# A change to a kernel

A Trainium2 kernel in raw Bass. Each change is traced through the code before it is run; then its result is given, and at the end why.

## The inputs

The reference program's inputs, by name, type and shape:

~~~text
x: float32 [8, 256, 128]
ctx_768: float32 [8, 512, 96]
mask_BxS2_bf1: bool [8, 512]
g_xattn: float32 [4]
g_ffn: float32 [4]
L0_xattn_Wq: float32 [128, 128]
L0_xattn_bq: float32 [128]
L0_xattn_Wk: float32 [96, 128]
L0_xattn_bk: float32 [128]
L0_xattn_Wv: float32 [96, 128]
L0_xattn_bv: float32 [128]
L0_xattn_Wo: float32 [128, 128]
L0_xattn_bo: float32 [128]
L0_ffn_W_exp: float32 [128, 512]
L0_ffn_b_exp: float32 [512]
L0_ffn_up_weights: float32 [9, 256, 2, 2]
L0_ffn_up_bias: float32 [512]
L0_ffn_down_weights: float32 [9, 256, 2, 2]
L0_ffn_W_con: float32 [512, 128]
L0_ffn_b_con: float32 [128]
L0_ffn_down_bias: float32 [128]
L1_xattn_Wq: float32 [128, 1024]
L1_xattn_Wk: float32 [96, 1024]
L1_xattn_Wv: float32 [96, 1024]
L1_xattn_Wo: float32 [1024, 128]
L1_xattn_bo: float32 [128]
L1_xattn_q_down: float32 [128, 32]
L1_xattn_q_up: float32 [32, 1024]
L1_xattn_q_alpha: float32 [1]
L1_xattn_k_down: float32 [96, 32]
L1_xattn_k_up: float32 [32, 1024]
L1_xattn_k_alpha: float32 [1]
L1_xattn_v_down: float32 [96, 32]
L1_xattn_v_up: float32 [32, 1024]
L1_xattn_v_alpha: float32 [1]
L1_xattn_o_down: float32 [1024, 32]
L1_xattn_o_up: float32 [32, 128]
L1_xattn_o_alpha: float32 [1]
L1_xattn_Wk_ipa: float32 [96, 1024]
L1_xattn_Wv_ipa: float32 [96, 1024]
L1_ffn_w_router: float32 [128, 8]
L1_ffn_w_up: float32 [7, 128, 512]
L1_ffn_w_gate: float32 [7, 128, 512]
L1_ffn_w_down: float32 [7, 512, 128]
L1_ffn_ws_up: float32 [128, 512]
L1_ffn_ws_gate: float32 [128, 512]
L1_ffn_ws_down: float32 [512, 128]
L2_xattn_Wq: float32 [128, 1024]
L2_xattn_Wk: float32 [96, 1024]
L2_xattn_Wv: float32 [96, 1024]
L2_xattn_Wo: float32 [1024, 128]
L2_xattn_bo: float32 [128]
L2_ffn_col_emb: float32 [16, 128]
L2_ffn_gate_w1: float32 [128, 64]
L2_ffn_gate_b1: float32 [64]
L2_ffn_gate_w2: float32 [64, 16]
L2_ffn_gate_b2: float32 [16]
L2_ffn_W_cols: float32 [16, 128, 32]
L2_ffn_b_cols: float32 [16, 32]
L2_ffn_proj_w: float32 [512, 128]
L2_ffn_proj_b: float32 [128]
L2_ffn_ln_g: float32 [128]
L2_ffn_ln_b: float32 [128]
L3_xattn_Wq: float32 [128, 128]
L3_xattn_Wk: float32 [96, 128]
L3_xattn_Wv: float32 [96, 128]
L3_xattn_Wo: float32 [128, 128]
L3_ffn_Wr: float32 [128, 8]
L3_ffn_br: float32 [8]
L3_ffn_W_up: float32 [4, 128, 341]
L3_ffn_b_up: float32 [4, 341]
L3_ffn_W_down: float32 [8, 341, 128]
L3_ffn_b_down: float32 [8, 128]
~~~

## The kernel

This version passes the check below. Parts that the changes do not touch are left out, as marked.

~~~python
from contextlib import ExitStack
import numpy as np
import concourse.bass as bass
from concourse import mybir
ALU = mybir.AluOpType
ACT = mybir.ActivationFunctionType
AXX = mybir.AxisListType.X
F32 = mybir.dt.float32
F16 = mybir.dt.float16
BF16 = mybir.dt.bfloat16
U8 = mybir.dt.uint8
U32 = mybir.dt.uint32
I32 = mybir.dt.int32
P = 128
B, SQ, D = 8, 256, 128
SK, DC = 512, 96
QT = SQ // P
KC = SK // P
NT = B * QT
HEADS = 16
HG = 4
NG = HEADS // HG
EPS = 1e-5
CLAMP = 10000.0
IPA = 4
RANK = 32
HIDE_ROW, HIDE_KEY = 30000.0, -30000.0
W_SCALE = 64.0
SHIFT_K = 64.0
MASK_Q, MASK_K = 60000.0, 60000.0
SEMAPHORES = []
def alloc(nc, ctx, name):
    def sb(n, shape, dt=F32):
        return ctx.enter_context(nc.sbuf_tensor(f"{name}_{n}", shape, dt))
    def ps(n, shape, dt=F32):
        return ctx.enter_context(nc.psum_tensor(f"{name}_{n}", shape, dt))
    def sem(n):
        SEMAPHORES.append(nc.alloc_semaphore(f"{name}_{n}"))
        return SEMAPHORES[-1]
# ... lines 40 to 50 left out
    def __init__(self, name, clip, bias, mask, out_bias, gate, opening_fill, step_fill):
        self.opening_fill, self.step_fill = opening_fill, step_fill
        self.name, self.clip, self.bias, self.mask, self.out_bias, self.gate = name, clip, bias, mask, out_bias, gate
        self.dh = D // HEADS
        self.scale = self.dh ** -0.5
        self.shift_k = MASK_K if mask else 1.0
        self.turns = {}
        for key in self.bank_order():
            self.turns[key] = len(self.turns)
# ... lines 60 to 80 left out
def narrow_attention(nc, sh, dram, res, const, folding=None):
    x_res, gates = res
    ident, identh, ones, eps, dense = const
# ... lines 84 to 86 left out
        sb, ps, sem = alloc(nc, ctx, sh.name)
# ... lines 88 to 95 left out
        xn, xnT = sb("xn", [P, QT, D]), sb("xnT", [P, SQ])
# ... lines 97 to 110 left out
        bank = ps("bank", [P, 512])
        loaded, preset, stats_ready, rstd_ready = sem("loaded"), sem("preset"), sem("stats_ready"), sem("rstd_ready")
        zeroed = sem("zeroed")
# ... lines 114 to 130 left out
        block = ctx.enter_context(nc.Block())
        loads = [(wk[0:DC, :], dram["Wk"]), (wv[0:DC, :], dram["Wv"])]
# ... lines 133 to 473 left out
PAIRS = HEADS // 2
# ... lines 475 to 479 left out
    def __init__(self, name, ipa, gate):
        self.name, self.ipa, self.gate = name, ipa, gate
        self.scale = 64 ** -0.5
        self.keys = SK - IPA if ipa else SK
        self.turns, self.hi_turns = {}, {}
        for n in self.steps():
            for key in self.mid_uses(n) + self.end_uses(n):
                self.turns[key] = len(self.turns)
                if key[0] in ("K", "Q", "XT"):
                    self.hi_turns[key] = len(self.hi_turns)
# ... lines 490 to 503 left out
        b, at = divmod(n, PAIRS)
# ... lines 505 to 510 left out
        if at in (3, 4) and 0 <= b - 1 < B:
# ... lines 512 to 515 left out
def wide_attention(nc, sh, dram, res, const):
    x_res, gates = res
    ident, identh, ones, eps = const
    ipa = sh.ipa
    inner = HEADS * 64
    with ExitStack() as ctx:
        sb, ps, sem = alloc(nc, ctx, sh.name)
# ... lines 523 to 525 left out
        wq_pair, wk_pair, wv_pair = ([sb(f"{n}_{part}", [P, inner], F16) for part in ("hi", "lo")]
                                     for n in ("wq", "wk", "wv"))
# ... lines 528 to 530 left out
        ctx_hi, ctx_lo = ([sb(f"ctx_{part}{i}", [P, SK], F16) for i in range(2)] for part in ("hi", "lo"))
        stats, mv = sb("stats", [P, NT, 6]), sb("mv", [P, NT, 2])
        lnv, rstd = sb("lnv", [P, NT]), sb("rstd", [P, NT])
        xn = sb("xn", [P, QT, D])
        xnT_hi, xnT_lo = sb("xnT_hi", [P, SQ], F16), sb("xnT_lo", [P, SQ], F16)
        k_hi, k_lo = ([sb(f"k_{part}{i}", [P, SK], F16) for i in range(8)] for part in ("hi", "lo"))
        q_hi, q_lo = ([sb(f"q_{part}{i}", [P, 2, SQ], F16) for i in range(4)] for part in ("hi", "lo"))
# ... lines 538 to 573 left out
        hi_ready = sem("hi_ready")
# ... lines 575 to 594 left out
        block = ctx.enter_context(nc.Block())
        loads = [(wk[0:DC, :], dram["Wk"]), (wq[:, :], dram["Wq"]), (wv[0:DC, :], dram["Wv"]),
                 (tail[:, :], dram["tail"]), (sel_sum[:, :, :], dram["sel_sum"]), (sel_r[:, :, :], dram["sel_r"]),
                 (wo[:, :, :], dram["Wo"].rearrange("(i p) n -> p i n", p=P)), (bo[:, :], dram["bo"].unsqueeze(0))]
# ... lines 599 to 919 left out
        def _(dve):
# ... lines 921 to 1004 left out
            if ipa:
# ... lines 1006 to 1024 left out
                for hh in range(2):
                    src = setup_ps(4 + hh)[:, 0:PAIRS * B * IPA].rearrange("p (i b t) -> p b i t", i=PAIRS, b=B)
                    dst = sel_w[:, :, :].rearrange("p b (i h t) -> p b i h t", i=PAIRS, h=2)
# ... lines 1028 to 1030 left out
                for hh in range(2):
                    for i in range(2):
                        dst = g_all[:, 8 * i:8 * i + 8, :].rearrange("p (a h) n -> p a h n", h=2)
# ... lines 1034 to 1039 left out
            for n in sh.steps():
# ... lines 1041 to 1046 left out
                    take(key)
                if at == 6 and 1 <= b + 2 < B:
                    normalise(b + 2)
                if ipa and at == 6 and 0 <= b < B:
# ... lines 1051 to 1057 stand in the diff
        stats, mv = sb("stats", [P, NT, 6]), sb("mv", [P, NT, 2])
        lnv, rstd = sb("lnv", [P, NT]), sb("rstd", [P, NT])
        turned = [ps(f"turned{i}", [P, 4, P]) for i in range(2)]
        loaded = sem("loaded")
# ... lines 1062 to 1064 left out
        turned_ready = sem("turned_ready")
        xnT_ready = sem("xnT_ready")
        with nc.Block() as block:
            @block.sync
# ... lines 1069 to 1074 stand in the diff
            def _(dve):
                for t in range(NT):
                    ins = dve.bn_stats(stats[:, t, :], x_res[:, t, :])
                ins.then_inc(stats_ready, 1)
                dve.wait_ge(stats_ready, 1)
                for t in range(NT):
                    ins = dve.bn_aggr(mv[:, t, :], stats[:, t, :])
                ins.then_inc(stats_ready, 1)
                dve.wait_ge(rstd_ready, 2)
                for t in range(NT):
                    ins = dve.tensor_scalar(xn[:, t, :], x_res[:, t, :], mv[:, t, 0:1], rstd[:, t:t + 1],
                                            ALU.subtract, ALU.mult)
                    if t % 4 == 3:
                        ins.then_inc(xn_ready, 1)
            @block.scalar
            def _(act):
                act.wait_ge(stats_ready, 2)
                act.activation(lnv[:, :], mv[:, :, 1], ACT.Ln, bias=eps[:, 0:1]).then_inc(rstd_ready, 1)
                act.wait_ge(rstd_ready, 1)
                act.activation(rstd[:, :], lnv[:, :], ACT.Exp, scale=-0.5).then_inc(rstd_ready, 1)
                for k in range(NT // 4):
                    act.wait_ge(turned_ready, k + 1)
                    act.copy(xnT[:, k * 512:(k + 1) * 512], turned[k % 2][:, :, :].rearrange("p t n -> p (t n)"))\
                       .then_inc(xnT_ready, 1)
            @block.tensor
            def _(pe):
                for k in range(NT // 4):
                    pe.wait_ge(xn_ready, k + 1)
                    if k >= 2:
                        pe.wait_ge(xnT_ready, k - 1)
                    for t in range(4):
                        ins = pe.transpose(turned[k % 2][:, t, :], xn[:, 4 * k + t, :], ident[:, :])
                    ins.then_inc(turned_ready, 1)
TB = 512
TT = TB // P
def mlp(nc, name, x_res, xnT, ones, func, jobs, scale=1.0):
    split = isinstance(xnT, tuple)
# ... lines 1112 to 1115 left out
    with ExitStack() as ctx:
        sb, ps, sem = alloc(nc, ctx, name + "m")
        chunks = max(len(j["up"]) for j in jobs)
        hid = [[sb(f"hid{i}_{c}", [P, TB]) for c in range(chunks)] for i in range(2)]
        sg = [sb(f"sg{i}", [P, TB]) for i in range(2)] if gated else None
        up_ps = [ps(f"up{i}", [P, TB]) for i in range(2)]
        gate_ps = [ps(f"gate{i}", [P, TB]) for i in range(2)] if gated else None
        down_ps = [ps(f"down{i}", [P, TT, D]) for i in range(2)]
        up_ready = sem("up_ready")
        sg_ready = sem("sg_ready")
# ... lines 1126 to 1232 left out
    hidden, stages = 512, 9
    matrix_ops, row_ops = 2 * 9 * 6, 9 * 6
    def __init__(self, nc, ctx, name, w):
        sb, _, sem = alloc(nc, ctx, name)
        hidden, stages = self.hidden, self.stages
        self.w = w
        self.w_exp, self.w_conT, self.b_exp = sb("w_exp", [P, hidden]), sb("w_conT", [P, hidden]), sb("b_exp", [1, hidden])
        self.up_bias, self.rows = sb("up_bias", [1, hidden]), sb("rows", [1, 2, D])
        self.up, self.down = sb("up", [P, stages, 1024]), sb("down", [P, stages, 1024])
        self.t = sb("t", [P, 4, hidden // 2])
        self.t_row = sb("t_row", [1, 4, hidden // 2])
        self.loaded = sem("loaded")
        self.matrix_step, self.row_step = sem("matrix_step"), sem("row_step")
    def load(self, act):
        w = self.w
        loads = [(self.w_exp[:, :], w["W_exp"]), (self.w_conT[:, :], w["W_conT"]), (self.b_exp[:, :], w["b_exp"].unsqueeze(0)),
                 (self.up_bias[:, :], w["up_bias"].unsqueeze(0)), (self.rows[:, 0, :], w["b_con"].unsqueeze(0)),
                 (self.rows[:, 1, :], w["down_bias"].unsqueeze(0))]
        for dst, src in ((self.up, w["up_weights"]), (self.down, w["down_weights"])):
            for n in range(self.stages):
                loads.append((dst[:, n, :], src[n].rearrange("k o i -> (k o i)").partition_broadcast(P)))
        for dst, src in loads:
# ... lines 1255 to 1259 left out
        first, second = divmod(which, 2)
        part = [t[:, i, :].rearrange("p (b s) -> p b s", s=n) for i in range(4)]
# ... lines 1262 to 1271 left out
        ins = eng.tensor_tensor(v[:, :, second, :], part[2 * second], part[2 * second + 1], ALU.add)
# ... lines 1273 to 1289 left out
def butterfly_ffn(nc, name, x_res, gates, const, ready):
    ident, _, _, _, ones, _ = const
    with ExitStack() as ctx:
        sb, ps, sem = alloc(nc, ctx, name)
        xn, xnT = sb("xn", [P, NT, D]), sb("xnT", [P, NT * P])
# ... lines 1295 to 1297 left out
        with ExitStack() as c2:
            _, ps, sem = alloc(nc, c2, name + "b")
            turned, column = ps("turned", [P, 4, D]), ps("column", [P, 4])
            turned_ready = sem("turned_ready")
            with nc.Block() as block:
                @block.vector
                def _(dve):
                    dve.wait_ge(turned_ready, 1)
                    dve.tensor_copy(w_con[:, :, :], turned[:, :, :])
                    dve.tensor_copy(bias[:, :], column[:, :])
                @block.tensor
                def _(pe):
                    for c in range(4):
                        at = slice(c * P, (c + 1) * P)
                        pe.matmul(column[:, c:c + 1], ready.b_exp[0:1, at], ones[0:1, 0:1], start=True, stop=False)
                        pe.matmul(column[:, c:c + 1], ready.up_bias[0:1, at], ones[0:1, 0:1], start=False, stop=True)
                    for c in range(4):
                        ins = pe.transpose(turned[:, c, :], ready.w_conT[:, c * P:(c + 1) * P], ident[:, :])
                    ins.then_inc(turned_ready, 1)
# ... lines 1317 to 1398 stand in the diff
    hidden = cols * neurons
    with ExitStack() as ctx:
        sb, ps, sem = alloc(nc, ctx, name)
        xn, xnT = sb("xn", [P, NT, D]), sb("xnT", [P, NT * P])
# ... lines 1403 to 1407 left out
        iota = sb("iota", [P, cols])
        weight = sb("weight", [P, NT, cols])
# ... lines 1410 to 1417 left out
        with ExitStack() as c2:
            sb2, ps, sem = alloc(nc, c2, name + "r")
# ... lines 1420 to 1425 left out
            gate_ps, sim_ps, ce_ps = ps("gate_ps", [P, NT, cols]), ps("sim_ps", [P, NT, cols]), ps("ce_ps", [P, cols])
            step, reci = sem("step"), sem("reci")
            act_step = sem("act_step")
            hg_ready, hg_done = sem("hg_ready"), sem("hg_done")
            gate_ready, ce_ready, sim_ready = sem("gate_ready"), sem("ce_ready"), sem("sim_ready")
# ... lines 1431 to 1451 left out
                def _(act):
                    act.wait_ge(step, 4)
                    act.activation(norm[:, :], n2[:, :], ACT.Sqrt)
                    act.activation(ce_n[:, :], ce_n[:, :], ACT.Sqrt).then_inc(act_step, 1)
                    for k in range(4):
                        act.wait_ge(hg_ready, k + 1)
                        act.activation(hg[:, k * 512:(k + 1) * 512], hg_ps[k % 2][:, :], ACT.Gelu, bias=b1[:, 0:1])\
                           .then_inc(hg_done, 1)
                    act.wait_ge(gate_ready, 1)
                    act.activation(sig[:, :, :], gate_ps[:, :, :], ACT.Sigmoid).then_inc(act_step, 1)
                    act.wait_ge(step, 11)
                    act.activation(e[:, :, :], z[:, :, :], ACT.Exp).then_inc(act_step, 1)
                @block.vector
                def _(dve):
                    def over(a):
                        return a[:, :].unsqueeze(2).broadcast_to([P, NT, cols])
# ... lines 1468 to 1516 left out
            up_ready = sem("up_ready")
# ... lines 1518 to 1520 left out
            hT_ready = sem("hT_ready")
            y_ready = sem("y_ready")
            y_done = sem("y_done")
            step, rstd_ready = sem("step"), sem("rstd_ready")
# ... lines 1525 to 1558 left out
                    def hidden_values(t):
                        act.wait_ge(up_ready, t + 1)
                        act.activation(hc[t % 2][:, :, :], up_ps[t % 2][:, :].rearrange("p (c n) -> p c n", c=cols), ACT.Gelu)\
                           .then_inc(hc_ready, 1)
# ... lines 1563 to 1610 left out
def choice_ffn(nc, name, x_res, gates, const, io, w):
    ident, _, _, _, ones, _ = const
# ... lines 1613 to 1616 left out
    with ExitStack() as ctx:
        sb, ps, sem = alloc(nc, ctx, name)
        xn, xnT = sb("xn", [P, NT, D]), sb("xnT", [P, NT * P])
        wr, br = sb("wr", [P, experts]), sb("br", [1, experts])
        wu, bu = sb("wu", [P, groups, width]), sb("bu", [P, 3, groups])
        wu_hi, wu_lo = sb("wu_hi", [P, groups, width], F16), sb("wu_lo", [P, groups, width], F16)
        x_hi, x_lo = sb("x_hi", [P, NT * P], F16), sb("x_lo", [P, NT * P], F16)
        wd, bd = sb("wd", [P, experts, 3, D]), sb("bd", [1, experts, D])
        same, before, masks = sb("same", [P, P]), sb("before", [P, P]), sb("masks", [P, rounds * tries], U32)
        weight = sb("weight", [P, experts, NT])
        loads = [(wr[:, :], w["Wr"]), (br[:, :], w["br"].unsqueeze(0)), (wu[:, :, :], w["W_up"].rearrange("g p f -> p g f")),
                 (bd[:, :, :], w["b_down"].unsqueeze(0)), (same[:, :], io["c_same"]), (before[:, :], io["c_before"]),
                 (masks[:, :], io["c_masks"])]
        for c, (at, n) in enumerate(spans):
# ... lines 1631 to 1633 left out
        with ExitStack() as c2:
            sb2, ps, sem = alloc(nc, c2, name + "r")
            logits, turned = ps("logits", [P, NT, experts]), ps("turned", [P, P])
# ... lines 1637 to 1647 left out
            step, e_ready, late = sem("step"), sem("e_ready"), sem("late")
# ... lines 1649 to 1651 left out
            hi_ready = sem("hi_ready")
            with nc.Block() as block:
                @block.gpsimd
                def _(pool):
                    pool.wait_ge(hi_ready, 1)
                    pool.tensor_tensor(x_lo[:, :], xnT[:, :], x_hi[:, :], ALU.subtract)
# ... lines 1658 to 1674 left out
                def _(act):
                    act.copy(x_hi[:, :], xnT[:, :]).then_inc(hi_ready, 1)
                    act.activation(wu_hi[:, :, :], wu[:, :, :], ACT.Copy, scale=W_SCALE).then_inc(hi_ready, 1)
                    act.wait_ge(step, 2)
                    act.activation(e[:, :, :], z[:, :, :], ACT.Exp).then_inc(e_ready, 1)
                @block.vector
                def _(dve):
                    def over(a):
                        return a[:, :].unsqueeze(2).broadcast_to([P, NT, experts])
# ... lines 1684 to 1698 left out
                    with dve.Fori(0, rounds) as i:
# ... lines 1700 to 1712 left out
                        dve.tensor_reduce(least_f, held[:, :], AXX, ALU.max).then_inc(settled, 1)
                    dve.wait_ge(settled, rounds + 1)
                    dve.tensor_scalar(gt[:, :], p[:, :], least_f, None, ALU.is_gt, ALU.add, accum_out=n_gt[:, :]).then_inc(step, 1)
                    dve.tensor_scalar(eq[:, :], p[:, :], least_f, None, ALU.is_equal, ALU.add, accum_out=n_eq[:, :]).then_inc(step, 1)
                    dve.wait_ge(step, 7)
                    dve.tensor_tensor_scan(rank[:, :], ones[:, 0:P], eq[:, :], 0.0, ALU.mult, ALU.add).then_inc(step, 1)
                    dve.wait_ge(pe_step, 3)
                    dve.tensor_scalar(kept[:, :], count_ps[:, 1:2], -1.0, float(chosen), ALU.mult, ALU.add).then_inc(step, 1)
                    dve.wait_ge(step, 9)
                    dve.tensor_tensor(room[:, :], kept[:, :], count_ps[:, 2:3], ALU.subtract).then_inc(step, 1)
# ... lines 1723 to 1726 left out
                    dve.tensor_tensor(rank[:, :], over_it[:, :], gt[:, :], ALU.add).then_inc(late, 1)
# ... lines 1728 to 1732 left out
        jobs = []
        for g in range(groups):
            up = [((wu_hi[:, g, at:at + n], wu_lo[:, g, at:at + n]), None, bu[0:n, c, g:g + 1], n) for c, (at, n) in enumerate(spans)]
            jobs.append({"up": up, "down": [([wd[0:n, e, c, :] for c, (_, n) in enumerate(spans)], [bd[0:1, e, :]],
                                             weight[:, e, :]) for e in (2 * g, 2 * g + 1)]})
        mlp(nc, name, x_res, (x_hi, x_lo), ones, ACT.Silu, jobs, scale=1.0 / W_SCALE)
def program(nc, io, layers):
    SEMAPHORES.clear()
    with ExitStack() as ctx:
        sb, ps, sem = alloc(nc, ctx, "top")
        x_res = sb("x_res", [P, NT, D])
        gates = sb("gates", [P, 8])
        gates_in = sb("gates_in", [P, 8])
        ident, bsel, ones = sb("ident", [P, P]), sb("bsel", [P, P]), sb("ones", [P, SK])
        identb, identh = sb("identb", [P, P], BF16), sb("identh", [P, P], F16)
        cvec, eps = sb("cvec", [P, 2]), sb("eps", [P, 1])
# ... lines 1749 to 1756 stand in the diff
                for dst, src in ((x_res[:, :, :], io["x"].rearrange("b (t p) d -> p (b t) d", p=P)),
                                 (gates_in[:, 0:4], io["g_xattn"].partition_broadcast(P)),
                                 (gates_in[:, 4:8], io["g_ffn"].partition_broadcast(P)),
# ... lines 1760 to 1762 left out
                    sp.dma_start(dst, src).then_inc(loaded, 16)
                for name in ("L0x", "L3x"):
                    for what in "kq":
                        rows = io[f"scratch_{name}_{what}"].rearrange("(h s d) n -> s h d n", h=HEADS, s=4)[3]
                        tail = io[f"c_{name}_{what}_tail"].unsqueeze(0).broadcast_to(list(rows.shape))
                        sp.dma_start(rows, tail).then_inc(stored, 16)
# ... lines 1769 to 1774 stand in the diff
                act.activation(gates[:, :], gates_in[:, :], ACT.Tanh).then_inc(ready, 1)
            @block.vector
# ... lines 1777 to 1782 stand in the diff
                dve.tensor_copy(mask_f[:, :], mask_in[:, :]).then_inc(ready, 1)
                dve.wait_ge(ready, 2)
                dve.tensor_scalar(mask_h[:, :], mask_f[:, :], 1.0, MASK_K, ALU.subtract, ALU.mult).then_inc(ready, 2)
        const = (ident, identb, cvec, bsel, ones, eps)
# ... lines 1787 to 1830 left out
        with nc.Block() as block:
            @block.sync
            def _(sp):
                sp.dma_start(io["out"].rearrange("b (t p) d -> p (b t) d", p=P), x_res[:, :, :]).then_inc(stored, 16)
                sp.wait_ge(stored, 16)
def constants():
    row = np.arange(P)
    ctx_tail = {}
    for n, hidden in (("", 0), ("_ipa", IPA)):
# ... lines 1840 to 1856 left out
    for name, shift_k, mask_q in (("L0x", 1.0, 0.0), ("L3x", MASK_K, MASK_Q)):
        tails[f"c_{name}_k_tail"] = np.zeros((8, SK), np.float16)
        tails[f"c_{name}_k_tail"][1:3] = shift_k
        tails[f"c_{name}_q_tail"] = np.zeros((8, SQ), np.float16)
# ... lines 1861 to 1866 stand in the diff
            "c_same": (row[:, None] % 8 == row % 8).astype(np.float32),
            "c_before": ((row[:, None] % 8 == row % 8) & (row[:, None] < row)).astype(np.float32),
            "c_masks": np.tile((np.arange(1, 8, dtype=np.uint32) << np.arange(27, -1, -3, dtype=np.uint32)[:, None])
# ... lines 1870 to 1872 left out
def kernel(**inputs):
# ... lines 1874 to 1881 left out
    for layer in ("L0", "L3"):
        heads = np.asarray(arrays.pop(f"{layer}_xattn_Wo")).reshape(2, 2, HG, D // HEADS, D)
        rows = np.zeros((HG, 4, D // HEADS, 2, D), np.float32)
        rows[:, 0:2] = heads.transpose(2, 1, 3, 0, 4)
        arrays[f"{layer}_xattn_Wo_rows"] = rows.reshape(P, 2, D)
    arrays["L0_ffn_W_conT"] = np.ascontiguousarray(np.asarray(arrays.pop("L0_ffn_W_con")).T)
    arrays["L3_ffn_b_upT"] = np.ascontiguousarray(np.asarray(arrays.pop("L3_ffn_b_up")).T)
    arrays |= constants()
# ... lines 1890 to 1895 stand in the diff
        io[f"scratch_{name}_q"] = nc.dram_tensor(f"scratch_{name}_q", (32 * HEADS, SQ), F16).ap()
    io["out"] = nc.dram_tensor("out_x", (B, SQ, D), F32, kind="ExternalOutput").ap()
    program(nc, io, LAYERS)
    result = run_bass_kernel_spmd(nc, [{f"in_{n}": a for n, a in arrays.items()}], core_ids=[0])
    return result.results[0]["out_x"]
~~~

## The check

Each version is built for the chip and then run in the instruction-level simulator with its race detector on. The run must end, and the outputs must be finite and agree with the reference within bounds. A version can fail by a data race, a semaphore race, a deadlock, NaN or inf, wrong values, a read of memory that it has not written, or a refusal by the build. The simulator fills memory that was never written with NaN and refuses most reads of bytes that still belong to an earlier tile.

## Change 1, to the kernel above

~~~diff
--- before.py
+++ after.py
@@ -1051,7 +1051,7 @@
                     small_softmax(b)
                 if at == 1 and 1 <= b <= B:
                     invert(b - 1)
-def layernorm_all(nc, name, x_res, xn, xnT, const, loads):
+def layernorm_all(nc, name, x_res, xn, xnT, const, loads, later=()):
     ident, _, _, _, _, eps = const
     with ExitStack() as ctx:
         sb, ps, sem = alloc(nc, ctx, name + "n")
@@ -1069,6 +1069,8 @@
             def _(sp):
                 for dst, src in loads:
                     sp.dma_start(dst, src).then_inc(loaded, 16)
+                for dst, src, arrived in later:
+                    sp.dma_start(dst, src).then_inc(arrived, 16)
                 if loads:
                     sp.wait_ge(loaded, 16 * len(loads))
             @block.vector
@@ -1317,82 +1319,312 @@
         mlp(nc, name, x_res, xnT, ones, ACT.Gelu, [{
             "up": [(ready.w_exp[:, c * P:(c + 1) * P], None, bias[:, c:c + 1], P) for c in range(4)],
             "down": [([w_con[:, c, :] for c in range(4)], [ready.rows[0:1, 0, :], ready.rows[0:1, 1, :]], gates[:, 4:5])]}])
+ROUTED, TILES = 7, 22
+AHEAD = 12
+class Routed:
+    def __init__(self):
+        shared = [("shared", t) for t in range(NT)]
+        self.jobs = shared[:AHEAD] + [("routed", i) for i in range(TILES)] + shared[AHEAD:]
+        self.step_of = {job: s for s, job in enumerate(self.jobs)}
+    def routed_at(self, s):
+        return self.jobs[s][1] if 0 <= s < len(self.jobs) and self.jobs[s][0] == "routed" else None
+    def routed_upto(self, s):
+        return sum(kind == "routed" for kind, _ in self.jobs[:s + 1])
 def expert_ffn(nc, name, x_res, gates, const, io, w):
-    ones = const[4]
-    hidden, routed = 512, 7
+    ident, ones = const[0], const[4]
+    hidden = 512
+    sh = Routed()
+    jobs, steps = sh.jobs, len(sh.jobs)
     with ExitStack() as ctx:
         sb, ps, sem = alloc(nc, ctx, name)
         xn, xnT = sb("xn", [P, NT, D]), sb("xnT", [P, NT * P])
-        wu, wg = sb("wu", [P, routed + 1, hidden]), sb("wg", [P, routed + 1, hidden])
-        wd = sb("wd", [P, routed + 1, 4, D])
-        pairs = {n: [sb(f"{n}_{part}", [P, routed + 1, hidden], F16) for part in ("hi", "lo")] for n in ("wu", "wg")}
+        wu, wg = sb("wu", [P, ROUTED + 1, hidden]), sb("wg", [P, ROUTED + 1, hidden])
+        wd = sb("wd", [P, ROUTED + 1, 4, D])
+        wu_hi, wu_lo, wg_hi, wg_lo = (sb(n, [P, ROUTED + 1, hidden], F16) for n in ("wu_hi", "wu_lo", "wg_hi", "wg_lo"))
         x_hi, x_lo = sb("x_hi", [P, NT * P], F16), sb("x_lo", [P, NT * P], F16)
-        wr, iota = sb("wr", [P, 8]), sb("iota", [P, 8])
-        weight = sb("weight", [P, 8, NT])
-        layernorm_all(nc, name, x_res, xn, xnT, const, [
-            (wr[:, :], w["w_router"]), (iota[:, :], io["c_iota8"]),
-            (wu[:, 0:routed, :], w["w_up"].rearrange("e p n -> p e n")), (wu[:, routed, :], w["ws_up"]),
-            (wg[:, 0:routed, :], w["w_gate"].rearrange("e p n -> p e n")), (wg[:, routed, :], w["ws_gate"]),
-            (wd[:, routed, :, :], w["ws_down"].rearrange("(c p) n -> p c n", p=P))]
-            + [(wd[:, e, :, :], w["w_down"][e].rearrange("(c p) n -> p c n", p=P)) for e in range(routed)])
+        wr, iota, before = sb("wr", [P, 8]), sb("iota", [P, 8]), sb("before", [P, P])
+        seg, marks, tile_no = sb("seg", [P, 8, NT]), sb("marks", [P, NT]), sb("tile_no", [P, TILES])
+        router_loaded, shared_loaded, up_loaded, down_loaded = (
+            sem(n) for n in ("router_loaded", "shared_loaded", "up_loaded", "down_loaded"))
+        layernorm_all(nc, name, x_res, xn, xnT, const, [], [
+            (wr[:, :], w["w_router"], router_loaded), (iota[:, :], io["c_iota8"], router_loaded),
+            (before[:, :], io["c_earlier"], router_loaded), (seg[:, :, :], io["c_seg"], router_loaded),
+            (marks[:, :], io["c_marks"], router_loaded), (tile_no[:, :], io["c_tile_no"], router_loaded),
+            (wg[:, ROUTED, :], w["ws_gate"], shared_loaded), (wu[:, ROUTED, :], w["ws_up"], shared_loaded),
+            (wd[:, ROUTED, :, :], w["ws_down"].rearrange("(c p) n -> p c n", p=P), shared_loaded),
+            (wg[:, 0:ROUTED, :], w["w_gate"].rearrange("e p n -> p e n"), up_loaded),
+            (wu[:, 0:ROUTED, :], w["w_up"].rearrange("e p n -> p e n"), up_loaded)]
+            + [(wd[:, e, :, :], w["w_down"][e].rearrange("(c p) n -> p c n", p=P), down_loaded) for e in range(ROUTED)])
         with ExitStack() as c2:
             sb2, ps, sem = alloc(nc, c2, name + "r")
-            logits = ps("logits", [P, NT, 8])
-            top, p_top, first = sb2("top", [P, NT]), sb2("p_top", [P, NT]), sb2("first", [P, NT])
-            z, e, eq, at = (sb2(n, [P, NT, 8]) for n in ("z", "e", "eq", "at"))
-            logits_ready, e_ready, step = sem("logits_ready"), sem("e_ready"), sem("step")
-            hi_ready = sem("hi_ready")
+            top, p_top, first, slot_f, w_tok = (sb2(n, [P, NT]) for n in ("top", "p_top", "first", "slot_f", "w_tok"))
+            z, e, eq, at, pos = (sb2(n, [P, NT, 8]) for n in ("z", "e", "eq", "at", "pos"))
+            total, upto, excl, over = (sb2(n, [P, 8, NT]) for n in ("total", "upto", "excl", "over"))
+            used, ends, base = sb2("used", [P, 8]), sb2("ends", [P, 8]), sb2("base", [P, 8])
+            passed, of_tile = sb2("passed", [P, TILES, 6]), sb2("of_tile", [P, TILES])
+            expert_i = sb2("expert_i", [P, TILES], I32)
+            put_at, get_at = sb2("put_at", [P, NT], U32), sb2("get_at", [P, NT], U32)
+            xs, ys, yg = sb2("xs", [P, TILES, D]), sb2("ys", [P, TILES, D]), sb2("yg", [P, NT, D])
+            xt_hi, xt_lo = ([sb2(f"xt_{part}{i}", [P, P], F16) for i in range(3)] for part in ("hi", "lo"))
+            sg, h, hT = ([sb2(f"{n}{i}", [P, hidden]) for i in range(2)] for n in ("sg", "h", "hT"))
+            up_ps, gate_ps = ([ps(f"{n}{i}", [P, hidden]) for i in range(2)] for n in ("up", "gate"))
+            hT_ps, y_ps, xT_ps, route_ps = (ps(n, [P, 4, P]) for n in ("hT_ps", "y_ps", "xT_ps", "route_ps"))
+            logits, within, totals = (route_ps[:, i, :].rearrange("p (t e) -> p t e", e=8) for i in range(3))
+            logits_ready, e_ready, one_hot_ready, ranks_ready = (
+                sem(n) for n in ("logits_ready", "e_ready", "one_hot_ready", "ranks_ready"))
+            step, tiles_ready, slots_ready = sem("step"), sem("tiles_ready"), sem("slots_ready")
+            x_hi_ready, x_lo_ready, w_hi_ready, w_ready = (
+                sem(n) for n in ("x_hi_ready", "x_lo_ready", "w_hi_ready", "w_ready"))
+            put, y_stored = sem("put"), sem("y_stored")
+            xs_loaded = [sem(f"xs_loaded{i}") for i in range(2)]
+            got = [sem(f"got{i}") for i in range(4)]
+            xT_ready, xt_hi_ready, xt_ready = sem("xT_ready"), sem("xt_hi_ready"), sem("xt_ready")
+            gate_ready, up_ready, sg_ready, h_ready = (sem(n) for n in ("gate_ready", "up_ready", "sg_ready", "h_ready"))
+            hT_ready, hT_taken, y_ready, y_taken = (sem(n) for n in ("hT_ready", "hT_taken", "y_ready", "y_taken"))
+            half = TILES // 2
+            x_slots, y_slots = io["x_slots"], io["y_slots"]
             with nc.Block() as block:
+                @block.sync
+                def _(sp):
+                    sp.wait_ge(put, 16 * NT)
+                    for i in range(2):
+                        rows = x_slots[i * half * P:(i + 1) * half * P, :]
+                        sp.dma_start(xs[:, i * half:(i + 1) * half, :], rows.rearrange("(t p) d -> p t d", p=P))\
+                          .then_inc(xs_loaded[i], 16)
+                    for i in range(TILES):
+                        sp.wait_ge(y_taken, sh.step_of["routed", i] + 1)
+                        sp.dma_start(y_slots[i * P:(i + 1) * P, :], ys[:, i, :]).then_inc(y_stored, 16)
+                @block.gpsimd
+                def _(pool):
+                    for k in range(4):
+                        cols = slice(k * 512, (k + 1) * 512)
+                        pool.wait_ge(x_hi_ready, k + 1)
+                        pool.tensor_tensor(x_lo[:, cols], xnT[:, cols], x_hi[:, cols], ALU.subtract).then_inc(x_lo_ready, 1)
+                    pool.wait_ge(io["slots_cleared"], 32)
+                    pool.wait_ge(slots_ready, 2)
+                    for t in range(NT):
+                        pool.indirect_dma_start(x_slots, bass.IndirectOffsetOnAxis(ap=put_at[:, t:t + 1], axis=0), xn[:, t, :],
+                                                None).then_inc(put, 16)
+                    pool.wait_ge(y_stored, 16 * TILES)
+                    for t in range(NT):
+                        pool.indirect_dma_start(yg[:, t, :], None, y_slots,
+                                                bass.IndirectOffsetOnAxis(ap=get_at[:, t:t + 1], axis=0)).then_inc(got[t // 4], 16)
                 @block.tensor
                 def _(pe):
+                    def front(s):
+                        kind, i = jobs[s]
+                        if s >= 2:
+                            pe.wait_ge(h_ready, s - 1)
+                        if kind == "shared":
+                            pe.wait_ge(x_lo_ready, i // 4 + 1)
+                            pe.wait_ge(w_ready, 1)
+                            hi, lo = (x[:, i * P:(i + 1) * P] for x in (x_hi, x_lo))
+                            def of(pair):
+                                return pair[:, ROUTED, :]
+                        else:
+                            pe.wait_ge(xt_ready, i + 1)
+                            pe.wait_ge(w_ready, ROUTED + 1)
+                            hi, lo = xt_hi[i % 3][:, :], xt_lo[i % 3][:, :]
+                            def of(pair):
+                                return pair[:, bass.ds(expert[i], 1), :].rearrange("p a n -> p (a n)")
+                        for dst, w_hi, w_lo, done in ((gate_ps, wg_hi, wg_lo, gate_ready), (up_ps, wu_hi, wu_lo, up_ready)):
+                            pe.matmul(dst[s % 2][:, :], hi, of(w_lo), start=True, stop=False)
+                            pe.matmul(dst[s % 2][:, :], hi, of(w_hi), start=False, stop=False)
+                            pe.matmul(dst[s % 2][:, :], lo, of(w_hi), start=False, stop=True).then_inc(done, 1)
+                    def turn_hidden(s):
+                        pe.wait_ge(h_ready, s + 1)
+                        if s:
+                            pe.wait_ge(hT_taken, s)
+                        for c in range(4):
+                            ins = pe.transpose(hT_ps[:, c, :], h[s % 2][:, c * P:(c + 1) * P], ident[:, :])
+                        ins.then_inc(hT_ready, 1)
+                    def down(s):
+                        kind, i = jobs[s]
+                        pe.wait_ge(hT_taken, s + 1)
+                        if s >= 4:
+                            pe.wait_ge(y_taken, s - 3)
+                        if kind == "routed":
+                            pe.wait_ge(down_loaded, 16 * ROUTED)
+                        for c in range(4):
+                            if kind == "shared":
+                                wdc = wd[:, ROUTED, c, :]
+                            else:
+                                wdc = wd[:, bass.ds(expert[i], 1), c, :].rearrange("p a n -> p (a n)")
+                            ins = pe.matmul(y_ps[:, s % 4, :], hT[s % 2][:, c * P:(c + 1) * P], wdc, start=(c == 0), stop=(c == 3))
+                        ins.then_inc(y_ready, 1)
+                    def turn_tokens(i):
+                        if i == 0 or i == half:
+                            pe.wait_ge(xs_loaded[i // half], 16)
+                        if i >= 4:
+                            pe.wait_ge(xt_ready, i - 3)
+                        pe.transpose(xT_ps[:, i % 4, :], xs[:, i, :], ident[:, :]).then_inc(xT_ready, 1)
+                    expert = {}
+                    pe.wait_ge(router_loaded, 16 * 6)
                     for t in range(NT):
                         ins = pe.matmul(logits[:, t, :], xnT[:, t * P:(t + 1) * P], wr[:, :], start=True, stop=True)
                     ins.then_inc(logits_ready, 1)
+                    pe.wait_ge(shared_loaded, 16 * 3)
+                    for s in range(steps + 2):
+                        if s == 2:
+                            pe.wait_ge(one_hot_ready, 1)
+                            flat = eq[:, :, :].rearrange("p t e -> p (t e)")
+                            pe.matmul(route_ps[:, 2, :], ones[:, 0:P], flat, start=True, stop=True)
+                            pe.matmul(route_ps[:, 1, :], before[:, :], flat, start=True, stop=True).then_inc(ranks_ready, 1)
+                        ahead = sh.routed_at(s + 1)
+                        if ahead is not None:
+                            if ahead == 0:
+                                pe.wait_ge(tiles_ready, 1)
+                            expert[ahead] = pe.value_load(expert_i[0:1, ahead:ahead + 1], min_val=0, max_val=ROUTED - 1)
+                        if s < steps:
+                            front(s)
+                        ahead = sh.routed_at(s + 2)
+                        if ahead is not None:
+                            turn_tokens(ahead)
+                        if 1 <= s <= steps:
+                            turn_hidden(s - 1)
+                        if s >= 2:
+                            down(s - 2)
                 @block.scalar
                 def _(act):
-                    act.copy(x_hi[:, :], xnT[:, :]).then_inc(hi_ready, 1)
-                    for n in range(routed + 1):
-                        act.activation(pairs["wu"][0][:, n, :], wu[:, n, :], ACT.Copy, scale=W_SCALE)
-                        act.activation(pairs["wg"][0][:, n, :], wg[:, n, :], ACT.Copy, scale=W_SCALE).then_inc(hi_ready, 1)
-                        if n == 3:
-                            act.wait_ge(step, 2)
-                            act.activation(e[:, :, :], z[:, :, :], ACT.Exp).then_inc(e_ready, 1)
+                    def split(n):
+                        act.activation(wg_hi[:, n, :], wg[:, n, :], ACT.Copy, scale=W_SCALE)
+                        act.activation(wu_hi[:, n, :], wu[:, n, :], ACT.Copy, scale=W_SCALE).then_inc(w_hi_ready, 1)
+                    act.copy(x_hi[:, 0:512], xnT[:, 0:512]).then_inc(x_hi_ready, 1)
+                    act.wait_ge(shared_loaded, 16 * 3)
+                    split(ROUTED)
+                    for k in range(1, 4):
+                        act.copy(x_hi[:, k * 512:(k + 1) * 512], xnT[:, k * 512:(k + 1) * 512]).then_inc(x_hi_ready, 1)
+                    act.wait_ge(step, 2)
+                    act.activation(e[:, :, :], z[:, :, :], ACT.Exp).then_inc(e_ready, 1)
+                    for s in range(steps + 1):
+                        if s < steps:
+                            act.wait_ge(gate_ready, s + 1)
+                            if s >= 2:
+                                act.wait_ge(h_ready, s - 1)
+                            act.activation(sg[s % 2][:, :], gate_ps[s % 2][:, :], ACT.Silu, scale=1.0 / W_SCALE).then_inc(sg_ready, 1)
+                        ahead = sh.routed_at(s + 2)
+                        if ahead is not None:
+                            act.wait_ge(xT_ready, ahead + 1)
+                            if ahead >= 3:
+                                act.wait_ge(up_ready, sh.step_of["routed", ahead - 3] + 1)
+                            act.copy(xt_hi[ahead % 3][:, :], xT_ps[:, ahead % 4, :]).then_inc(xt_hi_ready, 1)
+                        if s >= 1:
+                            act.wait_ge(hT_ready, s)
+                            if s >= 3:
+                                act.wait_ge(y_ready, s - 2)
+                            act.copy(hT[(s - 1) % 2][:, :], hT_ps[:, :, :].rearrange("p c n -> p (c n)")).then_inc(hT_taken, 1)
+                        if 3 <= s < 3 + ROUTED:
+                            if s == 3:
+                                act.wait_ge(up_loaded, 16 * 2)
+                            split(s - 3)
                 @block.vector
                 def _(dve):
-                    def over(a):
+                    def over_experts(a):
                         return a[:, :].unsqueeze(2).broadcast_to([P, NT, 8])
-                    dve.wait_ge(logits_ready, 1)
-                    dve.tensor_reduce(top[:, :], logits[:, :, :], AXX, ALU.max).then_inc(step, 1)
-                    dve.wait_ge(step, 1)
-                    dve.tensor_tensor(z[:, :, :], logits[:, :, :], over(top), ALU.subtract).then_inc(step, 1)
-                    dve.wait_ge(hi_ready, 1)
-                    dve.tensor_tensor(x_lo[:, :], xnT[:, :], x_hi[:, :], ALU.subtract)
-                    for n in range(routed + 1):
-                        dve.wait_ge(hi_ready, n + 2)
-                        for m, src in (("wu", wu), ("wg", wg)):
-                            dve.scalar_tensor_tensor(pairs[m][1][:, n, :], src[:, n, :], W_SCALE, pairs[m][0][:, n, :],
-                                                     ALU.mult, ALU.subtract)
-                    dve.wait_ge(e_ready, 1)
-                    dve.reduce_sum(p_top[:, :], e[:, :, :], AXX).then_inc(step, 1)
-                    dve.tensor_tensor(eq[:, :, :], logits[:, :, :], over(top), ALU.is_equal).then_inc(step, 1)
-                    dve.wait_ge(step, 4)
-                    dve.scalar_tensor_tensor(at[:, :, :], eq[:, :, :], -100.0,
-                                             iota[:, :].unsqueeze(1).broadcast_to([P, NT, 8]), ALU.mult, ALU.add).then_inc(step, 1)
-                    dve.wait_ge(step, 5)
-                    dve.tensor_reduce(first[:, :], at[:, :, :], AXX, ALU.min).then_inc(step, 1)
-                    dve.reciprocal(top[:, :], p_top[:, :]).then_inc(step, 1)
-                    dve.wait_ge(step, 7)
-                    dve.tensor_tensor(eq[:, :, :], at[:, :, :], over(first), ALU.is_equal).then_inc(step, 1)
-                    dve.tensor_scalar(p_top[:, :], top[:, :], gates[:, 5:6], 2.0, ALU.mult, ALU.mult).then_inc(step, 1)
-                    dve.wait_ge(step, 9)
-                    dve.tensor_tensor(weight[:, :, :].rearrange("p e t -> p t e"), eq[:, :, :], over(p_top), ALU.mult)
-        jobs = []
-        for e in range(routed + 1):
-            up = [tuple(tuple(part[:, e, c * P:(c + 1) * P] for part in pairs[n]) for n in ("wu", "wg")) + (None, P)
-                  for c in range(4)]
-            col = weight[:, e, :] if e < routed else gates[:, 5:6]
-            jobs.append({"up": up, "down": [([wd[:, e, c, :] for c in range(4)], [], col)]})
-        mlp(nc, name, x_res, (x_hi, x_lo), ones, ACT.Silu, jobs, scale=1.0 / W_SCALE)
+                    def split(n, k):
+                        dve.wait_ge(w_hi_ready, k)
+                        for src, hi, lo in ((wg, wg_hi, wg_lo), (wu, wu_hi, wu_lo)):
+                            ins = dve.scalar_tensor_tensor(lo[:, n, :], src[:, n, :], W_SCALE, hi[:, n, :], ALU.mult, ALU.subtract)
+                        ins.then_inc(w_ready, 1)
+                    def hidden_values(s):
+                        dve.wait_ge(sg_ready, s + 1)
+                        dve.wait_ge(up_ready, s + 1)
+                        if s >= 2:
+                            dve.wait_ge(hT_ready, s - 1)
+                        dve.scalar_tensor_tensor(h[s % 2][:, :], up_ps[s % 2][:, :], 1.0 / W_SCALE, sg[s % 2][:, :],
+                                                 ALU.mult, ALU.mult).then_inc(h_ready, 1)
+                    def take(s):
+                        kind, i = jobs[s]
+                        dve.wait_ge(y_ready, s + 1)
+                        if kind == "shared":
+                            dve.scalar_tensor_tensor(x_res[:, i, :], y_ps[:, s % 4, :], gates[:, 5:6], x_res[:, i, :],
+                                                     ALU.mult, ALU.add).then_inc(y_taken, 1)
+                        else:
+                            dve.tensor_copy(ys[:, i, :], y_ps[:, s % 4, :]).then_inc(y_taken, 1)
+                    def choose():
+                        dve.wait_ge(logits_ready, 1)
+                        dve.tensor_reduce(top[:, :], logits, AXX, ALU.max).then_inc(step, 1)
+                        dve.wait_ge(step, 1)
+                        dve.tensor_tensor(z[:, :, :], logits, over_experts(top), ALU.subtract).then_inc(step, 1)
+                        dve.tensor_tensor(eq[:, :, :], logits, over_experts(top), ALU.is_equal).then_inc(step, 1)
+                        dve.wait_ge(step, 3)
+                        dve.scalar_tensor_tensor(at[:, :, :], eq[:, :, :], -100.0,
+                                                 iota[:, :].unsqueeze(1).broadcast_to([P, NT, 8]), ALU.mult, ALU.add).then_inc(step, 1)
+                        dve.wait_ge(step, 4)
+                        dve.tensor_reduce(first[:, :], at[:, :, :], AXX, ALU.min).then_inc(step, 1)
+                        dve.wait_ge(step, 5)
+                        dve.tensor_tensor(eq[:, :, :], at[:, :, :], over_experts(first), ALU.is_equal).then_inc(one_hot_ready, 1)
+                    def place():
+                        dve.wait_ge(ranks_ready, 1)
+                        dve.tensor_copy(total[:, :, :], totals.rearrange("p t e -> p e t")).then_inc(step, 1)
+                        dve.wait_ge(step, 6)
+                        flat = [a[:, :, :].rearrange("p e t -> p (e t)") for a in (upto, seg, total)]
+                        dve.tensor_tensor_scan(*flat, 0.0, ALU.mult, ALU.add).then_inc(step, 1)
+                        dve.wait_ge(step, 7)
+                        dve.tensor_tensor(excl[:, :, :], upto[:, :, :], total[:, :, :], ALU.subtract)
+                        dve.tensor_tensor(over[:, :, :], upto[:, :, NT - 1:NT].broadcast_to([P, 8, NT]),
+                                          marks[:, :].unsqueeze(1).broadcast_to([P, 8, NT]), ALU.is_gt).then_inc(step, 1)
+                        dve.wait_ge(step, 8)
+                        dve.reduce_sum(used[:, :], over[:, :, :], AXX).then_inc(step, 1)
+                        dve.wait_ge(step, 9)
+                        dve.tensor_tensor_scan(ends[:, :], ones[:, 0:8], used[:, :], 0.0, ALU.mult, ALU.add).then_inc(step, 1)
+                        dve.wait_ge(step, 10)
+                        dve.tensor_tensor(used[:, :], ends[:, :], used[:, :], ALU.subtract).then_inc(step, 1)
+                        dve.tensor_tensor(passed[:, :, :], tile_no[:, :].unsqueeze(2).broadcast_to([P, TILES, 6]),
+                                          ends[:, 0:6].unsqueeze(1).broadcast_to([P, TILES, 6]), ALU.is_ge).then_inc(step, 1)
+                        dve.wait_ge(step, 11)
+                        dve.tensor_scalar(base[:, 0:ROUTED], used[:, 0:ROUTED], float(P), None, ALU.mult)
+                        dve.tensor_tensor(pos[:, :, :], within, excl[:, :, :].rearrange("p e t -> p t e"), ALU.add).then_inc(step, 1)
+                        dve.wait_ge(step, 13)
+                        dve.tensor_tensor(at[:, :, :], pos[:, :, :], base[:, :].unsqueeze(1).broadcast_to([P, NT, 8]), ALU.add)\
+                           .then_inc(step, 1)
+                        dve.wait_ge(step, 14)
+                        dve.tensor_tensor(pos[:, :, :], at[:, :, :], eq[:, :, :], ALU.mult).then_inc(step, 1)
+                        dve.wait_ge(step, 15)
+                        dve.reduce_sum(slot_f[:, :], pos[:, :, :], AXX).then_inc(step, 1)
+                        dve.reduce_sum(of_tile[:, :], passed[:, :, :], AXX).then_inc(step, 1)
+                        dve.wait_ge(step, 16)
+                        dve.tensor_copy(put_at[:, :], slot_f[:, :]).then_inc(slots_ready, 1)
+                        dve.tensor_scalar(get_at[:, :], slot_f[:, :], float(TILES * P), None, ALU.min).then_inc(slots_ready, 1)
+                        dve.wait_ge(step, 17)
+                        dve.tensor_copy(expert_i[:, :], of_tile[:, :]).then_inc(tiles_ready, 1)
+                    def weigh():
+                        dve.wait_ge(e_ready, 1)
+                        dve.reduce_sum(p_top[:, :], e[:, :, :], AXX).then_inc(step, 1)
+                        dve.wait_ge(step, 18)
+                        dve.reciprocal(top[:, :], p_top[:, :]).then_inc(step, 1)
+                        dve.wait_ge(step, 19)
+                        dve.tensor_scalar(p_top[:, :], top[:, :], gates[:, 5:6], 2.0, ALU.mult, ALU.mult).then_inc(step, 1)
+                        dve.wait_ge(step, 20)
+                        dve.scalar_tensor_tensor(w_tok[:, :], first[:, :], ROUTED - 100.5, p_top[:, :], ALU.is_lt, ALU.mult)\
+                           .then_inc(step, 1)
+                    dve.memset(base[:, ROUTED:8], float(TILES * P))
+                    dve.wait_ge(router_loaded, 16 * 6)
+                    choose()
+                    split(ROUTED, 1)
+                    hidden_values(0)
+                    hidden_values(1)
+                    place()
+                    for s in range(steps + 2):
+                        if 2 <= s < steps:
+                            hidden_values(s)
+                        ahead = sh.routed_at(s + 2)
+                        if ahead is not None:
+                            dve.wait_ge(xt_hi_ready, ahead + 1)
+                            dve.tensor_tensor(xt_lo[ahead % 3][:, :], xT_ps[:, ahead % 4, :], xt_hi[ahead % 3][:, :], ALU.subtract)\
+                               .then_inc(xt_ready, 1)
+                        if s >= 2:
+                            take(s - 2)
+                        if s == 2:
+                            weigh()
+                        if 3 <= s < 3 + ROUTED:
+                            split(s - 3, s - 1)
+                    dve.wait_ge(step, 21)
+                    dve.wait_ge(y_taken, steps)
+                    for t in range(NT):
+                        if t % 4 == 0:
+                            dve.wait_ge(got[t // 4], 16 * 4)
+                        dve.scalar_tensor_tensor(x_res[:, t, :], yg[:, t, :], w_tok[:, t:t + 1], x_res[:, t, :], ALU.mult, ALU.add)
 def column_ffn(nc, name, x_res, gates, const, io, w):
     ident, _, _, _, ones, eps = const
     cols, neurons, gate_dim = 16, 32, 64
@@ -1749,8 +1981,11 @@
         mask_in, mask_f = sb("mask_in", [B, SK], U8), sb("mask_f", [B, SK])
         mask_h = sb("mask_h", [B, SK], F16)
         dense = sb("dense", [P, SK], F16)
+        zeros = sb("zeros", [P, D])
         loaded, ready, stored = sem("loaded"), sem("ready"), sem("stored")
         mask_rows = io["scratch_mask"]
+        zeroed, slots_cleared = sem("zeroed"), sem("slots_cleared")
+        io = io | {"slots_cleared": slots_cleared}
         with nc.Block() as block:
             @block.sync
             def _(sp):
@@ -1769,6 +2004,10 @@
                 sp.wait_ge(ready, 4)
                 sp.dma_start(mask_rows, mask_h[:, :]).then_inc(stored, 16)
                 sp.wait_ge(stored, 5 * 16)
+                sp.wait_ge(zeroed, 1)
+                rows = io["x_slots"][0:TILES * P, :].rearrange("(t p) d -> p t d", p=P)
+                sp.dma_start(rows, zeros[:, :].unsqueeze(1).broadcast_to([P, TILES, D])).then_inc(slots_cleared, 16)
+                sp.dma_start(io["y_slots"][TILES * P:TILES * P + 1, :], zeros[0:1, :]).then_inc(slots_cleared, 16)
             @block.scalar
             def _(act):
                 act.wait_ge(loaded, 7 * 16)
@@ -1777,6 +2016,7 @@
             def _(dve):
                 dve.memset(ones[:, :], 1.0)
                 dve.memset(dense[:, :], 1.0)
+                dve.memset(zeros[:, :], 0.0).then_inc(zeroed, 1)
                 dve.memset(eps[:, :], EPS)
                 dve.wait_ge(loaded, 7 * 16)
                 dve.tensor_copy(identb[:, :], identh[:, :])
@@ -1861,6 +2101,10 @@
         tails[f"c_{name}_q_tail"][0] = mask_q
     return {"c_tail": ctx_tail[""], "c_tail_ipa": ctx_tail["_ipa"], "c_sel_sum": sel_sum, "c_sel_r": sel_r, "c_sel": sel, "c_bsel": bsel,
             "c_ident": np.eye(P, dtype=np.float32),
+            "c_earlier": (row[:, None] < row).astype(np.float32),
+            "c_seg": np.tile((np.arange(NT) > 0).astype(np.float32), (P, 8, 1)),
+            "c_marks": np.tile(np.arange(NT, dtype=np.float32) * P, (P, 1)),
+            "c_tile_no": np.tile(np.arange(TILES, dtype=np.float32), (P, 1)),
             "c_iota8": np.tile(np.arange(8, dtype=np.float32), (P, 1)),
             "c_iota16": np.tile(np.arange(16, dtype=np.float32), (P, 1)),
             "c_identh": np.eye(P, dtype=np.float16),
@@ -1890,6 +2134,8 @@
     io = {n: nc.dram_tensor(f"in_{n}", a.shape, mybir.dt.from_np(a.dtype), kind="ExternalInput").ap()
           for n, a in arrays.items()}
     io["scratch_mask"] = nc.dram_tensor("scratch_mask", (B, SK), F16).ap()
+    io["x_slots"] = nc.dram_tensor("x_slots", (TILES * P + NT * P, D), F32).ap()
+    io["y_slots"] = nc.dram_tensor("y_slots", (TILES * P + 1, D), F32).ap()
     io["scratch_g"] = nc.dram_tensor("scratch_g", (64, B, D), F32).ap()
     for name in ("L0x", "L3x"):
         io[f"scratch_{name}_k"] = nc.dram_tensor(f"scratch_{name}_k", (32 * HEADS, SK), F16).ap()
~~~

### Trace

1. The hunks in order.
   - `layernorm_all`: new `later` list of (dst, src, semaphore), with no wait inside the block.
   - `expert_ffn`: rewritten as token routing, with 16 shared and 22 routed jobs. It uses DRAM `x_slots`/`y_slots`, eight PSUM tensors, SBUF `xs`, `ys`, `yg` and many semaphores.
   - `program`: `zeros`, `zeroed`, `slots_cleared`, and two clearing DMAs.
   - `constants`: `c_earlier`, `c_seg`, `c_marks`, `c_tile_no`.
   - `kernel`: two DRAM tensors, of 22*128+16*128 = 4864 rows and 2817 rows.

2. PSUM. `up_ps` 2, `gate_ps` 2, `hT_ps`, `y_ps`, `xT_ps`, `route_ps`: eight tensors of 2 KiB, exactly eight banks. `layernorm_all` holds `turned` only inside its own ExitStack. Space closes.

3. SBUF of the layer, bytes per partition.
   - Outer: xn 8192, xnT 8192; wu, wg, wd 16384 each = 49152; four F16 weights of 8192 = 32768; x_hi, x_lo 8192; wr 32, iota 32, before 512, seg 512, marks 64, tile_no 88. Sum 107736.
   - Inner: five [P,NT] 320; five [P,NT,8] 2560; four 2048; used, ends, base 96; passed 528; of_tile 88; expert_i 88; put/get 128; xs, ys 11264 each = 22528; yg 8192; xt six times 256 = 1536; sg, h, hT six times 2048 = 12288. Sum 50400.
   - Total is about 158 KB. Top adds x_res 8192, ones 2048, ident and bsel 1024, dense 1024, masks about 3.5 KB and zeros 512, so near 175 KB. The usable amount is about 208 KiB (212992 bytes). Other persistent tensors, such as the butterfly preload, may be live: `up` and `down` are 36864 each, too large beside this layer. The placement lines are left out, but the old version held 107 KB plus `mlp` buffers (hid 8*2048, sg 4096), about 130 KB, so growth is about 30 KB. If the 73728-byte preload were live, the old total would already be about 130+17+80 = 227 KB, above the limit. It is therefore not live here, and space closes.

4. Does the router wait for its data? `router_loaded` gets six DMAs and the waits are 96. `shared_loaded` gets three, waits 48. `up_loaded` two, waits 32. `down_loaded` seven, waits 112. Each wait is the full sum, so a partial sum cannot meet it. Within a later loop use, `split(0)` on ACT waits `up_loaded` at s=3. DVE's `split` reads `wg` raw after `w_hi_ready`, which follows ACT's wait. DVE's first split reads shared weights after ACT's `shared_loaded` wait. PE's `wd[:, ROUTED]` follows its own `shared_loaded` wait. Closed.

5. DVE counts on `step`: top 1, z 2, eq 3, at 4, first 5, total 6, upto 7, over 8, used 9, ends 10, used 11, passed 12, pos 13, at 14, pos 15, slot_f 16, of_tile 17, p_top 18, top 19, p_top 20, w_tok 21.
   - `wait_ge(step, 11)` precedes `base`, which reads `used` (11). `excl` has no increment, but `over` follows it on the same queue and the `step` 8 wait covers it; strict FIFO makes this order.
   - Is `base` complete at `step` 13? It precedes `pos` (13). Yes.
   - `base` column 7 comes from the first memset, followed by many waited instructions.
   - `passed` (12) is covered by 13. ACT's z wait is 2; `step` is incremented only by DVE. Counts agree.

6. Is `eq` rewritten while `at` reads it? `at` is waited at 4. PE reads `eq` after `one_hot_ready`. `place` later reads `eq`, and DVE needs its own completion of that write: `ranks_ready` comes through PE after `one_hot_ready`. Closed.
   `over` as a tensor and `used` overwritten in place have the same element order. Fine. `place` writes `at` after `first` was produced and waited at 5. The second reader of `at`, the `is_equal` write of `eq`, is ordered by `ranks_ready`.

7. Values. The scan multiplies state by `seg` (0 at t=0) and adds `total`, so it gives per-expert prefixes. `tensor_tensor_scan(*flat, 0.0, mult, add)`: output upto, data0 seg, data1 total. `total` is the ones-matmul of `eq`, rearranged e,t. `within` uses `before[k,m]=k<m`, so earlier rows. `over` counts marks 128*t below the expert's count, t 0..15, so ceil(count/128). Over seven experts, 2048 tokens need at most 16+6 = 22 tiles. Good. Expert 7 (skip) gets base 22*128 = 2816, positions up to 4863, inside 4864 rows. `get_at` is min(slot, 2816), the zero row. The tile's expert counts `ends[0:6] <= tile`, maximum 6. Inactive tiles use expert 6 on zero rows. `w_tok`: first = e-100, below -93.5 for e<=6. The router has 8 columns and `first` is the minimal index. Good.

8. PSUM bank conflicts. `route_ps`: logits go in sub 0 by 16 matmuls before `logits_ready`. PE then writes subs 2 and 1 at s=2, after `one_hot_ready`, and DVE has finished its logits reads by then. `place` reads after `ranks_ready`. ACT does not read it. Closed.
   `xT_ps`: one bank with four slots. PE writes slot i+1 while ACT or DVE reads slot i? `turn_tokens(i)` waits only `xt_ready >= i-3` for i>=4, so nothing stops the transpose of token tile 1 while ACT copies tile 0. ACT can also copy `ahead+1` while DVE subtracts `ahead`. The Trainium skill's PSUM page says different engines on one bank and quadrant collide at any address.

9. Follow tile 0 and 1: `turn_tokens(0)` runs at s=10, increments `xT_ready` to 1. `front(11)` waits `h_ready` 10, which is DVE's `hidden_values(9)`; this does not depend on tile 0's copy. Then `turn_tokens(1)` writes bank `xT_ps`. ACT's copy of tile 0 occurs at ACT s=10, after its `silu(10)`. Before PE's `turn_tokens(1)` there are `turn_hidden(9)` and `down(8)` at PE s=10; `turn_hidden(9)` waits `hT_taken` 9, which ACT increments at s=9, before tile 0's copy. `down(8)` waits `hT_taken` 9. `front(11)` waits `h_ready` 10. None requires ACT's copy at s=10. So PE's transpose 1 and ACT's read of slot 0 are unordered by semaphores.

10. The same for `y_ps`: PE writes slot s%4 under `y_taken >= s-3`, while DVE reads another slot of the same bank. At s=1, `down(1)` waits only `hT_taken` 2, while DVE's `take(0)` may be running. It is a bank overlap too.

11. Does the check treat disjoint columns as a conflict? The unchanged choice code shows nothing on this. The unchanged columns are printed only in part: `down_ps` there is double-buffered by bank, and `turned` by bank, a hint that banks had been kept apart. The hardware statement is explicit, so the finding stands on the rule.

12. Remaining places. Deadlock: sp's `y_taken` waits and pool's `y_stored` wait form a chain without return; PE s=10 `turn_tokens(0)` needs `xs_loaded`, needing `put`, needing `slots_ready`, produced by DVE `place`, which runs after `hidden_values(1)`. PE reaches `ranks_ready` at s=2 before `front(2)`, needing `one_hot_ready` there and, for `turn_hidden(0)` before it, `h_ready` 1. `hidden_values(1)` needs `front(1)`, no `hT` wait. No cycle. The put DMAs target distinct rows, the get DMAs distinct slices of `yg`, and both use full-sum waits; `x_slots` reading waits 256. `got[i]` waits 64 with four each. Reading y row 2816 is ordered by `slots_cleared` 32.

13. `xt_hi` reuse waits PE's `up_ready` for three earlier; `xt_lo` on DVE follows `xt_hi_ready` of that reuse. `h`, `hT`, `sg` waits close. Forecast: arithmetic, space and counts hold; the unordered sharing of `xT_ps` and `y_ps` banks between PE and its readers is the first fault expected, a PSUM bank conflict.

Verdict before the run: it fails with a data race (chance of passing: 40 in 100).

### Result

The version failed with a data race.

~~~text
PsumBankConflict: PSUM bank conflict (core 0): PE WRITE(L1fr_y_ps) and the earlier DVE READ(L1fr_y_ps) both use PSUM bank 5, partitions 0-31, and nothing orders them: the earlier instruction is DVE instruction #1021 and engine PE is only synchronized with DVE instructions through #1020.
Prior Instruction I-16248 : DVE TensorScalarPtr wait:S[L1fr_y_ready]>=1 out=[dt.float32@top_x_res_set:[[2048, 128], [1, 128]]] in=[dt.float32@L1fr_y_ps_set:[[512, 128], [1, 128]], dt.float32@top_gates_set+5:[[8, 128], [1, 1]], dt.float32@top_x_res_set:[[2048, 128], [1, 128]]] op0=AluOpType.mult reverse0=False op1=AluOpType.add reverse1=False apply_transpose=False is_tensor_scalar_addr=False is_scalar_tensor_tensor=True is_tensor_tensor_scan=False negate_second_output=False  update:S[L1fr_y_taken]++1
Current Instruction I-14132 :  PE Matmult wait:S[L1fr_hT_taken]>=2 out=[dt.float32@L1fr_y_ps_set+128:[[512, 128], [1, 128]]] in=[dt.float32@L1f_wd_set+3584:[[4096, 128], [1, 128]], dt.float32@L1fr_hT1_set:[[512, 128], [1, 128]]] start_tensor_calc=True stop_tensor_calc=False tile_size=(128, 128) tile_position=(0, 0) 
~~~

## Trying a fix

Step 10 found it: PE's `down(1)`, writing `L1fr_y_ps` at element 128, meets DVE #1021, `take(0)`, in bank 5 after only `hT_taken` 2. Step 9's `xT_ps` gap is the same slip. With all eight banks taken, each PE write must await its predecessor's last reader.

~~~diff
--- before.py
+++ after.py
@@ -1442,6 +1442,6 @@
                         kind, i = jobs[s]
                         pe.wait_ge(hT_taken, s + 1)
-                        if s >= 4:
-                            pe.wait_ge(y_taken, s - 3)
+                        if s >= 1:
+                            pe.wait_ge(y_taken, s)
                         if kind == "routed":
                             pe.wait_ge(down_loaded, 16 * ROUTED)
@@ -1456,6 +1456,6 @@
                         if i == 0 or i == half:
                             pe.wait_ge(xs_loaded[i // half], 16)
-                        if i >= 4:
-                            pe.wait_ge(xt_ready, i - 3)
+                        if i >= 1:
+                            pe.wait_ge(xt_ready, i)
                         pe.transpose(xT_ps[:, i % 4, :], xs[:, i, :], ident[:, :]).then_inc(xT_ready, 1)
                     expert = {}
~~~

`down(s)` now follows `take(s - 1)`, and `turn_tokens(i)` follows DVE's subtraction for tile i - 1, itself after ACT's copy. ACT's next copy waits for PE, so ACT and DVE also stay apart. No cycle appears: at PE iteration s both waits need only iteration s - 1 of DVE, which needs earlier PE work. Space is unchanged. The remaining risk is a later fault in routing, indirect DMAs or left-out lines that this early stop hid. Chance of passing: 77 in 100.

The patched version passed the check.

The pass confirms that the two waits suffice for the checker, though the patched version was not run on a chip. The patch cures the reported `y_ps` fault. The `xT_ps` wait follows from the code, but no run tested it alone. Given up is PE writing one slot while another engine reads a neighbour, so four slots in either tensor no longer buy overlap. The printed code shows no further place to mend.

## Why change 1 failed

The deciding rule, on the Trainium skill's PSUM page and in the message, goes by bank and 32-partition quadrant, so disjoint columns do not separate two engines. Before the change this layer went through `mlp`, whose `down_ps` is two tensors of one bank each; its waits are left out, so that they kept PE and the reader apart is likely.

A chip would be harmed whenever the two overlap: that page measures TensorE write against VectorE read on one bank and quadrant raising `PSUM_COLLISION`, disjoint columns included, with reads mostly wrong. How often the two would overlap in this kernel has not been measured.

The trace in hindsight. Step 10 decided it. The result settles step 11's doubt: the checker treats disjoint columns of one bank as a conflict. Steps 8 and 9 name a second fault, in `xT_ps`; the code supports it, but it was not reported. The patched version does not have it, since PE's wait on `xt_ready` covers DVE's subtract, which itself waited for ACT's copy. Step 12's finding of no deadlock holds for the patched version too, which ran to its end. Step 3 leaned on left-out placement lines for which other tensors are live, and step 11 on the layout of other tensors as a hint.

To carry over. When a change packs several rotating slots into one PSUM bank, check that any two accesses by different engines to that bank and quadrant, reads and writes alike, are ordered one way or the other, and not only the accesses to the same slot.
